# A change to a kernel

A Trainium2 kernel in raw Bass. Each change is traced through the code before it is run; then its result is given, and at the end why.

## The inputs

The reference program's inputs, by name, type and shape:

~~~text
x: float32 [16, 128, 256]
ctx_512: float32 [16, 128, 64]
L0_attn_Wk: float32 [256, 256]
L0_attn_bk: float32 [256]
L0_attn_Wv: float32 [256, 256]
L0_attn_bv: float32 [256]
L0_attn_Wr: float32 [256, 256]
L0_attn_br: float32 [256]
L0_attn_Wo: float32 [256, 256]
L0_attn_bo: float32 [256]
L0_attn_tmk: float32 [1, 1, 256]
L0_attn_tmv: float32 [1, 1, 256]
L0_attn_tmr: float32 [1, 1, 256]
L0_attn_time_decay: float32 [256]
L0_attn_time_first: float32 [256]
L0_ffn_rn_pre1: float32 [256]
L0_ffn_rn_pre2: float32 [256]
L0_ffn_rn_post1: float32 [256]
L0_ffn_rn_post2: float32 [256]
L0_ffn_rn_post: float32 [256]
L0_ffn_w_gate: float32 [256, 1024]
L0_ffn_w_up: float32 [256, 1024]
L0_ffn_w_down: float32 [1024, 256]
L0_ffn_router_w: float32 [256, 8]
L0_ffn_router_scale: float32 [256]
L0_ffn_per_expert_scale: float32 [8]
L0_ffn_we_gate: float32 [8, 256, 128]
L0_ffn_we_up: float32 [8, 256, 128]
L0_ffn_we_down: float32 [8, 128, 256]
L1_attn_Wq: float32 [2048, 256]
L1_attn_Wk: float32 [512, 256]
L1_attn_Wv: float32 [512, 256]
L1_attn_Wo: float32 [256, 2048]
L1_attn_qn_w: float32 [128]
L1_attn_kn_w: float32 [128]
L1_xattn_Wq: float32 [256, 256]
L1_xattn_Wkv_expand: float32 [512, 64]
L1_xattn_Wout: float32 [256, 256]
L1_ffn_w_gate: float32 [1024, 256]
L1_ffn_w_up: float32 [1024, 256]
L1_ffn_w_down: float32 [256, 1024]
~~~

## The kernel

This version passes the check below. Parts that the changes do not touch are left out, as marked.

~~~python
from contextlib import ExitStack
import numpy as np
import concourse.bass as bass
from concourse import mybir
ALU = mybir.AluOpType
ACT = mybir.ActivationFunctionType
AX = mybir.AxisListType
F32 = mybir.dt.float32
BF16 = mybir.dt.bfloat16
F32R = mybir.dt.float32r
P = 128
NB = 16
D = 256
KC = D // P
GB = 4
NG = NB // GB
BANK = 512
# ... lines 18 to 20 left out
ROW = P + 1
CHUNK = GB * ROW
Q_HEADS, KV_HEADS, HD = 32, 8, 8
# ... lines 24 to 42 left out
CONST = {}
# ... lines 44 to 51 left out
def need(engine, sem, count):
    if not isinstance(count, int) or count > 0:
        engine.wait_ge(sem, count)
class Own:
    def __init__(self, engine, sem):
        self.engine, self.sem, self.n = engine, sem, 0
# ... lines 58 to 61 left out
    def wait(self, n=None):
        self.engine.wait_ge(self.sem, self.n if n is None else n)
# ... lines 64 to 76 left out
def load(nc, net):
# ... lines 78 to 80 left out
    sp.dma_start(net.rows[:], dram["rows"]).then_inc(net.in_small, 16)
# ... lines 82 to 100 left out
def inverse_root(pool, own, out, value, scratch, scale, eps, half):
    own.wait(own.did(pool.tensor_scalar(scratch, value, scale, eps, ALU.mult, ALU.add)))
# ... lines 103 to 109 left out
    for first, end in ((0, head), (head, NB)):
        scale_of(pool, own, net, scratch, aggregated, ready, first, end)
def rwkv(nc, net, sem):
    with ExitStack() as ctx:
        def sb(name, shape, dt=F32):
            return ctx.enter_context(nc.sbuf_tensor(name, shape, dt))
# ... lines 116 to 128 left out
        ps = ctx.enter_context(nc.psum_tensor("rw_psum", [P, 8, BANK], F32))
# ... lines 130 to 135 left out
        turned = sem("rw_turned")
# ... lines 137 to 140 left out
        taken = sem("rw_taken")
# ... lines 142 to 154 left out
        def tokens(tile, back=0, c=None):
            rows = flat(tile).rearrange("p (g w) -> p g w", w=ROW)[:, :, 1 - back:ROW - back]
            return rows if c is None else rows[:, GB * c:GB * c + GB, :]
        def now(name, c=None):
            rows = state[name][:, 1:1 + KC * GB * ROW].rearrange("p (g w) -> p g w", w=ROW)[:, :, 1:ROW]
            return rows if c is None else rows[:, GB * c:GB * c + GB, :]
        def before(name, c=None):
# ... lines 162 to 164 left out
        def by_row(tile, c=None):
            rows = tile.rearrange("p c (j t) -> p (c j) t", t=P)
# ... lines 167 to 189 left out
        def _(pe):
            def turn(g):
# ... lines 192 to 197 left out
                mm.then_inc(turned, 1)
# ... lines 199 to 228 left out
            ident = net.const[:, CONST["ident"]]
# ... lines 230 to 243 left out
        def _(act):
            def pad_h(g):
                act.wait_ge(turned, g + 1)
# ... lines 247 to 250 left out
            def take(g, m):
                tile, func, bias, scale, read, times = (
# ... lines 253 to 257 left out
                for c in range(KC):
                    act.activation(tokens(tile, 0, c),
                                   ps[:, 2 + 2 * m + c, :].rearrange("p (j t) -> p j t", t=P),
                                   func, bias=bias(c), scale=scale).then_inc(taken, 1)
            def weigh(g, n, tile):
                act.wait_ge(exponent, 2 * 4 * g + 2 * (n + 1))
                act.activation(tokens(tile), tokens(tile), ACT.Exp).then_inc(weight, 1)
            act.wait_ge(net.in_small, 16 * 3)
            act.activation(exp_decay[:], net.fvec[:, DECAY:DECAY + KC], ACT.Exp).then_inc(decay_exp, 1)
# ... lines 267 to 281 left out
        def _(dve):
# ... lines 283 to 285 left out
            def normalise(g):
                need(dve, turned, g)
                for j in range(GB):
                    b = GB * g + j
                    h = dve.tensor_scalar(h_tok[:, j, :], net.x[:, b, :], net.mean_var[:, b, 0:1],
                                          net.rstd[:, bass.ds(b, 1)], ALU.subtract, ALU.mult)
                h.then_inc(normed, 1)
            def scan(g, more, first):
                dve.wait_ge(taken, 3 * KC * g + KC)
# ... lines 295 to 317 left out
                dve.wait_ge(taken, 3 * KC * g + 2 * KC)
# ... lines 319 to 331 left out
                dve.wait_ge(taken, 3 * KC * (g + 1))
# ... lines 333 to 389 left out
        last = isinstance(t, int) and t == NB - 1
# ... lines 391 to 399 left out
def pairs(engine, one, steps=NB):
# ... lines 401 to 407 left out
def earlier(t, s, u, n, units):
    return (t, s, u - n) if u >= n else (t - 1, 1 - s, u - n + units)
def gqa(nc, net, sem):
    U, RINGS, PTS = KV_HEADS, 4, 4
    VW = 32
    SCALE = float(HD) ** -0.5
# ... lines 414 to 423 left out
    with ExitStack() as ctx:
        def sb(name, shape, dt=F32):
            return ctx.enter_context(nc.sbuf_tensor(name, shape, dt))
# ... lines 427 to 429 left out
        kbd = sb("gq_keys_diagonal", [P, 2, U, 4, P], F32R)
        values = sb("gq_values", [P, 2, KV_HEADS, VW])
        weights, weights_t = sb("gq_weights", [P, RINGS, BANK]), sb("gq_weights_t", [P, PTS, BANK])
# ... lines 433 to 436 left out
        ps = ctx.enter_context(nc.psum_tensor("gq_psum", [P, 8, BANK], F32))
# ... lines 438 to 448 left out
        turned = sem("gq_turned")
        taken = sem("gq_taken")
        scored = sem("gq_scored")
        topped = sem("gq_topped")
        shifted = sem("gq_shifted")
        weighed = sem("gq_weighed")
# ... lines 455 to 482 left out
        def _(pool):
# ... lines 484 to 493 left out
            def split_h(t, s):
                h = h_tok[:, s].rearrange("p (u d) -> p u d", d=HD).unsqueeze(2).broadcast_to([P, U * 4, 2, HD])
                pool.wait_ge(normed, t + 1)
                if not (isinstance(t, int) and t == 0):
                    pool.wait_ge(turned, half(t - 1, 1) + 1)
# ... lines 499 to 527 left out
        def _(pe):
            ident = net.const[:, CONST["ident"]]
            def head(t, c):
# ... lines 531 to 535 left out
                mm.then_inc(turned, 1)
            def scores(t, s, u):
                if u % 4 == 0:
                    pe.wait_ge(taken, half(t, u // 4) + 1)
                if u == 0:
                    pe.wait_ge(keys_set[s], set_by(t, s))
                need(pe, shifted, U * t + u - 3)
                pe.matmul(ps[:, u % 4, :], h_t[:, s, u, :], kbd[:, s, u, :, :],
                          start=True, stop=True).then_inc(scored, 1)
            def turn(t, s, u):
                pe.wait_ge(weighed, U * t + u + 1)
# ... lines 547 to 550 left out
                mm.then_inc(turned, 1)
            def attend(t, s, u):
                pe.wait_ge(taken, unit(t, u) + 1)
                c, g = u // 4, 32 * (u % 4)
                if u == 0:
                    pe.wait_ge(values_in, t + 1)
                if u % 4 == 0:
                    need(pe, out_read, 2 * t + c - 1)
                pe.matmul(ps[g:g + VW, O + c, :], values[:, s, u, :], weights_t[:, u % PTS],
                          start=True, stop=True).then_inc(attended, 1)
            def turn_out(t, c):
                pe.wait_ge(out_taken, 2 * t + c + 1)
                for j in range(4):
                    mm = pe.transpose(ps[:, O + c, j * P:j * P + P], out_t[:, c, j * P:j * P + P], ident)
                mm.then_inc(out_turned, 1)
# ... lines 566 to 591 left out
        def _(act):
            def take_head(t, s, c):
                act.wait_ge(turned, half(t, c) + 1)
                need(act, scored, U * (t - 2) + 4 * c + 4)
                act.activation(h_t[:, s, 4 * c:4 * c + 4].rearrange("p u t -> p (u t)"), ps[:, bank(half, t, c), :],
                               ACT.Copy).then_inc(taken, 1)
            def weigh(t, u):
                act.wait_ge(shifted, U * t + u + 1)
                act.activation(weights[:, u % RINGS], weights[:, u % RINGS], ACT.Exp,
                               scale=SCALE).then_inc(weighed, 1)
            def take(t, s, u):
                act.wait_ge(turned, unit(t, u) + 1)
                need(act, attended, U * t + u - 3)
                act.activation(weights_t[:, u % PTS], ps[:, bank(unit, t, u), :],
                               ACT.Copy).then_inc(taken, 1)
            def take_out(t, c):
                act.wait_ge(attended, U * t + 4 * c + 4)
                need(act, out_turned, 2 * t + c - 1)
                act.activation(out_t[:, c], ps[:, O + c, :], ACT.Copy).then_inc(out_taken, 1)
# ... lines 611 to 627 left out
        def _(dve):
            def normalise(t, s):
                need(dve, h_split, t - 1)
                dve.tensor_scalar(h_tok[:, s, :], net.x[:, t, :], net.mean_var[:, t, 0:1],
                                  net.rstd[:, bass.ds(t, 1)], ALU.subtract, ALU.mult).then_inc(normed, 1)
            def rows(u):
                return ps[:, u % 4, :].rearrange("p (j t) -> p j t", t=P)
            def maximum(t, u):
                dve.wait_ge(scored, U * t + u + 1)
                need(dve, shifted, U * t + u - 3)
                dve.tensor_reduce(top[:, u % 4, :], rows(u), AX.X, ALU.max).then_inc(topped, 1)
            def shift(t, s, u):
                dve.wait_ge(topped, U * t + u + 1)
                if not (isinstance(t, int) and t == 0 and u < RINGS):
                    bt, _, bu = earlier(t, s, u, RINGS, U)
                    dve.wait_ge(turned, unit(bt, bu) + 1)
                dve.tensor_tensor(weights[:, u % RINGS].rearrange("p (j t) -> p j t", t=P), rows(u),
                                  wide(top[:, u % 4, :], [P, 4, P]), ALU.subtract).then_inc(shifted, 1)
# ... lines 646 to 676 left out
            dve.memset(kbd[:, 0].bitcast(F32), 0.0).then_inc(zeroed, 1)
            dve.wait_ge(rstd_ready, 1)
            normalise(0, 0)
            dve.memset(kbd[:, 1].bitcast(F32), 0.0).then_inc(zeroed, 1)
# ... lines 681 to 694 left out
def experts(nc, net, sem):
    STEPS = HC + EXPERTS
    with ExitStack() as ctx:
        def sb(name, shape, dt=F32):
            return ctx.enter_context(nc.sbuf_tensor(name, shape, dt))
# ... lines 700 to 716 left out
        ps = ctx.enter_context(nc.psum_tensor("ex_psum", [P, 8, BANK], F32))
# ... lines 718 to 721 left out
        turned = sem("ex_turned")
        taken = sem("ex_taken")
# ... lines 724 to 738 left out
        weighed = sem("ex_weighed")
# ... lines 740 to 754 left out
        def _(pool):
# ... lines 756 to 767 left out
            def normalise(g, n):
                pool.wait_ge(squared, 3 * GB * g + GB * (n + 1))
                link(pool.tensor_tensor(scratch3[:], squares[:, n], eps[:], ALU.add))
                pool.tensor_tensor(norm[:, n], scratch3[:], net.half[:, 0:GB], ALU.pow).then_inc(norm_ready, 1)
                own.again()
# ... lines 773 to 786 left out
        def _(pe):
            ident = net.const[:, CONST["ident"]]
            def turn(g):
# ... lines 790 to 794 left out
                mm.then_inc(turned, 1)
            def route(g):
                pe.wait_ge(taken, KC * (g + 1))
# ... lines 798 to 819 left out
            def down(g, q):
# ... lines 821 to 827 left out
                if q > HC + 1:
                    pe.wait_ge(weighed, EXPERTS * g + q - HC - 1)
                hi, lo, _ = parts(q)[2]
                for n, (h, w) in enumerate(((high, hi), (high, lo), (low, hi))):
                    if n == 2:
                        pe.wait_ge(low_ready, STEPS * g + q + 1)
                    for j in range(GB):
                        first = q >= HC or q == 0
                        mm = pe.matmul(ps[:, down_bank(q) + j // 2, (j % 2) * D:(j % 2) * D + D],
                                       h[:, q % 2, j * P:j * P + P], w,
                                       start=(first and n == 0 and j % 2 == 0), stop=(q >= HC - 1 and n == 2),
                                       skip_group_check=True)
# ... lines 840 to 852 left out
        def _(act):
            def take(g):
                act.wait_ge(turned, g + 1)
                need(act, up_full, STEPS * g)
                for c in range(KC):
                    act.activation(h_t[:, c, :], ps[:, c, :], ACT.Copy).then_inc(taken, 1)
# ... lines 859 to 870 left out
            def one(g, first, last):
                for q in range(STEPS):
# ... lines 873 to 881 left out
                    if q == 1:
                        act.wait_ge(logits_read, g + 1)
                        act.activation(prob[:], prob[:], ACT.Exp).then_inc(prob_ready, 1)
# ... lines 885 to 893 left out
            def mixture_squares(g):
                act.wait_ge(weighed, EXPERTS * (g + 1))
# ... lines 896 to 906 left out
        def _(dve):
# ... lines 908 to 910 left out
            def normalise(g):
                need(dve, turned, g)
                for j in range(GB):
                    b = GB * g + j
                    h = dve.tensor_scalar(h_tok[:, j, :], net.x[:, b, :], net.mean_var[:, b, 0:1],
                                          net.rstd[:, bass.ds(b, 1)], ALU.subtract, ALU.mult)
                h.then_inc(normed, 1)
# ... lines 918 to 961 left out
            def weigh(g, e):
                q = HC + e
                dve.wait_ge(down_done, STEPS * g + q + 1)
                if e > 0:
                    dve.wait_ge(weighed, EXPERTS * g + e)
# ... lines 967 to 976 left out
                w.then_inc(weighed, 1)
# ... lines 978 to 1039 left out
def windowed(nc, net, sem):
    PIECES = ["v", "k", "q0", "q1", "q2", "q3", "o0", "o1", "o2", "o3"]
    LOW_BY_DVE, LOW_BY_POOL = ["v", "k", "q0", "q1", "o2", "o3"], ["q2", "q3", "o0", "o1"]
    U = KVH
    ORDER = [("p", -1, 3), ("q", 0, 1), ("h", 1, 0), ("p", 0, 0), ("q", 0, 2), ("p", 0, 1),
# ... lines 1045 to 1047 left out
    def bank_of(what, g=0):
        return TR + next(i for i, (w, _, h) in enumerate(ORDER) if (w, h) == (what, g)) % 2
    def number(what, t, g=0):
        if what == "h" and isinstance(t, int) and t == 0:
            return 0
        if what == "q" and g >= 2 and isinstance(t, int) and t == NB - 1:
            return 6 * t + 2 + g
        return 6 * t + {"h": -2, "k": 1, "q": (2, 3, 5, 6)[g]}[what]
    with ExitStack() as ctx:
        def sb(name, shape, dt=F32):
            return ctx.enter_context(nc.sbuf_tensor(name, shape, dt))
# ... lines 1059 to 1064 left out
        weights, weights_t = sb("wi_weights", [P, 2, 4, P]), sb("wi_weights_t", [P, 2, BANK])
# ... lines 1066 to 1070 left out
        sums, scale = sb("wi_sums", [P, 3, 4]), sb("wi_scale", [P, 5, 4])
# ... lines 1072 to 1075 left out
        mask, ident_b = sb("wi_mask", [P, 4, P], BF16), sb("wi_ident", [P, P], BF16)
        ps = ctx.enter_context(nc.psum_tensor("wi_psum", [P, 8, BANK], F32))
# ... lines 1078 to 1086 left out
        proj_taken = sem("wi_proj_taken")
# ... lines 1088 to 1092 left out
        turned = sem("wi_turned")
# ... lines 1094 to 1096 left out
        scored = sem("wi_scored")
        bias_ready = sem("wi_bias")
        weighed = sem("wi_weighed")
# ... lines 1100 to 1131 left out
        def _(pool):
# ... lines 1133 to 1158 left out
            def normalise(t, g):
                pool.wait_ge(inverted, U * t + g + 1)
                pool.tensor_tensor(weights[:, g % 2], weights[:, g % 2], wide(inverse[:, g % 2], [P, 4, P]),
                                   ALU.mult).then_inc(normalised, 1)
# ... lines 1163 to 1185 left out
        def _(pe):
            ident = net.const[:, CONST["ident"]]
            def turn_h(t, s):
                pe.wait_ge(normed, t + 1)
                need(pe, turned_p_taken, U * (t - 1))
                for c in range(KC):
                    mm = pe.transpose(ps[:, bank_of("h"), c * P:c * P + P], h_tok[:, s, c * P:c * P + P], ident)
                mm.then_inc(turned, 1)
            def turn_heads(what, t, g):
                pe.wait_ge(rotated, of_five(what, t, g) + 1)
                if what == "k":
                    pe.wait_ge(turned_taken, number("q", t - 1, 3) + 1 if not (isinstance(t, int) and t == 0) else 1)
                elif g == 0:
                    need(pe, turned_p_taken, U * (t - 1) + 3)
                elif g == 2 and isinstance(t, int) and t == NB - 1:
                    pe.wait_ge(turned_p_taken, U * t)
                elif g == 2:
                    pe.wait_ge(turned_taken, number("h", t + 1) + 1)
                    pe.wait_ge(h_low_ready, t + 2)
                else:
                    pe.wait_ge(turned_taken, number("q", t, g - 1) + 1)
                for j in range(4):
                    mm = pe.transpose(ps[:, bank_of(what, g), j * P:j * P + P], straight[:, slot(what, g), j, :], ident)
                mm.then_inc(turned, 1)
            def turn_weights(t, g):
                pe.wait_ge(normalised, U * t + g + 1)
                if g == 3:
                    pe.wait_ge(turned_taken, (number("k", t + 1) + 1) if not (isinstance(t, int) and t == NB - 1)
                               else number("q", t, 3) + 1)
                elif g == 0:
                    pe.wait_ge(turned_taken, number("q", t, 1) + 1)
                else:
                    pe.wait_ge(turned_p_taken, U * t + g)
                for j in range(4):
                    mm = pe.transpose(ps[:, bank_of("p", g), j * P:j * P + P], weights[:, g % 2, j, :], ident)
                mm.then_inc(turned_p, 1)
# ... lines 1222 to 1226 left out
            def project(what, t, s, g):
                n = of_six(what, t, g)
                need(pe, proj_taken, n - 1)
                if what == "v":
                    pe.wait_ge(turned_taken, number("h", t) + 1)
                    pe.wait_ge(h_low_ready, t + 1)
                name = f"q{g}" if what == "q" else what
                if isinstance(t, int) and t == 0:
# ... lines 1235 to 1241 left out
            def scores(t, s, g):
                if g == 0:
                    pe.wait_ge(turned_taken, number("k", t) + 1)
                pe.wait_ge(turned_taken, number("q", t, g) + 1)
                need(pe, weighed, 4 * (U * t + g - 1))
                bank = ps[:, SC + g % 2, :]
                pe.matmul(bank, ident_b[:], mask.rearrange("p j t -> p (j t)"), start=True, stop=False,
                          skip_group_check=True)
                for j in range(4):
                    mm = pe.matmul(bank[:, j * P:j * P + P], q_t[:, g % 2, j, :], k_t[:, s, g, :],
                                   start=False, stop=(j == 3), skip_group_check=True)
                mm.then_inc(scored, 1)
            def attend(t, s, g):
                pe.wait_ge(turned_p_taken, U * t + g + 1)
                need(pe, attended_taken, U * t + g)
                need(pe, out_low_ready, U * t + g)
                pe.matmul(ps[:, AV, :], values[:, s, g * DH:g * DH + DH], weights_t[:, g % 2],
                          start=True, stop=True).then_inc(attended, 1)
            def project_out(t, g):
# ... lines 1261 to 1264 left out
                if isinstance(t, int) and t == 0:
                    split(f"o{g}")
                hi, lo = piece(w_high, f"o{g}"), piece(w_low, f"o{g}")
                for n, (out, w) in enumerate(((out_high, hi), (out_high, lo), (out_low, hi))):
                    for j in range(4):
                        mm = pe.matmul(ps[:, OUT, 0:D], out[:, g % 2, j, :], w[:, j, :],
                                       start=(g == 0 and n == 0 and j == 0), stop=(g == 3 and n == 2 and j == 3),
                                       skip_group_check=True)
                mm.then_inc(output, 1)
            def one(t, s, first, last):
                for g in range(U):
# ... lines 1276 to 1279 left out
                    scores(t, s, g)
# ... lines 1281 to 1283 left out
                    if g > 0 or not first:
                        pt, _, pg = earlier(t, s, g, 1, U)
                        turn_weights(pt, pg)
                    if g > 1 or not first:
                        pt, _, pg = earlier(t, s, g, 2, U)
                        project_out(pt, pg)
                    if g > 0 or not first:
                        attend(*earlier(t, s, g, 1, U))
                    if g < 3:
                        turn_heads("q", t, g + 1)
                    elif not last:
                        turn_heads("k", t + 1, 0)
                        turn_heads("q", t + 1, 0)
                    if g == 0 and not last:
                        turn_h(t + 1, 1 - s)
            turn_h(0, 0)
# ... lines 1300 to 1305 left out
            turn_weights(NB - 1, 3)
            project_out(NB - 1, 2)
            attend(NB - 1, 1, 3)
            project_out(NB - 1, 3)
        @block.scalar
        def _(act):
            def take(what, t, s, g):
                act.wait_ge(projected, of_six(what, t, g) + 1)
                bank = ps[:, PJ + of_six(what, 0, g) % 2, :]
                if what == "v":
                    need(act, attended, U * (t - 1))
                    act.activation(values[:, s], bank, ACT.Copy).then_inc(proj_taken, 1)
# ... lines 1318 to 1324 left out
                act.activation(raw[:, at].rearrange("p j d -> p (j d)"), bank, ACT.Copy).then_inc(proj_taken, 1)
                act.wait_ge(proj_taken, of_six(what, t, g) + 1)
# ... lines 1327 to 1330 left out
            def take_turned(what, t, s, g=0):
                act.wait_ge(turned, number(what, t, g) + 1)
                bank = ps[:, bank_of(what, g), :]
# ... lines 1334 to 1338 left out
                need(act, scored, U * (t - 1) if what == "k" else U * t + g - 1)
                tile = k_t[:, s] if what == "k" else q_t[:, g % 2]
                act.activation(tile.rearrange("p j t -> p (j t)"), bank, ACT.Copy).then_inc(turned_taken, 1)
            def weigh(t, g):
                w = U * t + g
                act.wait_ge(bias_ready, w + 1)
                need(act, turned_p, w - 1)
                need(act, inverted, w - 1)
                for j in range(4):
                    act.activation(weights[:, g % 2, j, :], ps[:, SC + g % 2, j * P:j * P + P], ACT.Exp,
                                   bias=bias[:, g % 2, j:j + 1], scale=scale[:, g, j:j + 1],
                                   accum_out=total[:, g % 2, j:j + 1]).then_inc(weighed, 1)
# ... lines 1351 to 1355 left out
            def one(t, s, first, last):
                for g in range(U):
                    for item in ahead(t, s, g, last):
                        take(*item)
                    weigh(t, g)
                    if g > 0 or not first:
                        pt, _, pg = earlier(t, s, g, 1, U)
# ... lines 1363 to 1365 left out
                    elif not last:
# ... lines 1367 to 1384 left out
        def _(dve):
# ... lines 1386 to 1388 left out
            def normalise(t, s):
                if not (isinstance(t, int) and t < 2):
                    dve.wait_ge(turned, number("h", t - 2) + 1)
                dve.tensor_scalar(h_tok[:, s, :], net.x[:, t, :], net.mean_var[:, t, 0:1],
                                  net.rstd[:, bass.ds(t, 1)], ALU.subtract, ALU.mult).then_inc(normed, 1)
            def split_h(t, s):
                dve.wait_ge(turned_taken, number("h", t) + 1)
                need(dve, projected, of_six("q", t - 2, 3) + 1)
                dve.tensor_tensor(h_low[:, s].rearrange("p c t -> p (c t)"), ps[:, bank_of("h"), 0:D],
# ... lines 1398 to 1405 left out
            def rotate(what, t, s, g):
# ... lines 1407 to 1416 left out
                if what == "k":
                    need(dve, turned, number("k", t - 1) + 1)
                elif g >= 2:
                    dve.wait_ge(turned, number("q", t, g - 2) + 1)
                elif not (isinstance(t, int) and t == 0):
                    dve.wait_ge(turned, number("q", t - 1, g + 2) + 1)
# ... lines 1423 to 1430 left out
            def maximum(t, g):
                dve.wait_ge(scored, U * t + g + 1)
                own.did(dve.tensor_reduce(top[:, g % 2], ps[:, SC + g % 2, :].rearrange("p (j t) -> p j t", t=P),
                                          AX.X, ALU.max))
            def shift(t, g):
# ... lines 1436 to 1438 left out
                need(dve, weighed, 4 * (w - 1))
                dve.scalar_tensor_tensor(bias[:, g % 2], top[:, g % 2], -1.0, scale[:, g], ALU.mult,
                                         ALU.mult).then_inc(bias_ready, 1)
            def take_weights(t, g):
                w = U * t + g
                dve.wait_ge(turned_p, w + 1)
                need(dve, attended, w - 1)
                dve.tensor_copy(weights_t[:, g % 2], ps[:, bank_of("p", g), :]).then_inc(turned_p_taken, 1)
            def invert(t, g):
                w = U * t + g
                dve.wait_ge(weighed, 4 * (w + 1))
# ... lines 1450 to 1456 left out
            def one(t, s, first, last):
                for g in range(U):
                    if g == 0 and not last:
                        normalise(t + 1, 1 - s)
                    maximum(t, g)
                    if g > 0 or not first:
                        pt, _, pg = earlier(t, s, g, 1, U)
                        take_weights(pt, pg)
# ... lines 1465 to 1473 left out
                    if g > 0 or not first:
                        pt, _, pg = earlier(t, s, g, 1, U)
# ... lines 1476 to 1481 left out
            normalise(0, 0)
# ... lines 1483 to 1487 left out
            for name, row, factor in (("q", "L1_attn_qn_w", 1.0), ("k", "L1_attn_kn_w", float(DH) ** 0.5)):
                w = net.rows[:, ROWS[row]]
# ... lines 1490 to 1502 left out
            dve.tensor_copy(ident_b[:], net.const[:, CONST["ident"]]).then_inc(tables_ready, 1)
            dve.tensor_copy(mask[:], net.const[:, CONST["window"]].unsqueeze(1)
# ... lines 1505 to 1507 left out
            for name in LOW_BY_DVE[4:]:
                take_low(dve, name, low_dve)
            pairs(dve, one)
            take_weights(NB - 1, 3)
            split_out(NB - 1, 3)
            finish(NB - 1)
# ... lines 1514 to 1520 stand in the diff
    def number(what, t, u=0):
        if what == "h":
            return 0 if isinstance(t, int) and t == 0 else 5 * t - 4
        return 5 * t + 2 + u - (isinstance(t, int) and t == NB - 1)
    def begun(t, n):
        return not (isinstance(t, int) and t < n)
    with ExitStack() as ctx:
        def sb(name, shape, dt=F32):
            return ctx.enter_context(nc.sbuf_tensor(name, shape, dt))
        h_tok, h_t = sb("cr_h_tok", [P, 2, D]), sb("cr_h_t", [P, KC, P])
# ... lines 1531 to 1537 stand in the diff
        scratch = sb("cr_scratch", [P, NB])
        mask, ident_b = sb("cr_mask", [P, 4, P], BF16), sb("cr_ident", [P, P], BF16)
        ps = ctx.enter_context(nc.psum_tensor("cr_psum", [P, 8, BANK], F32))
        aggregated = sem("cr_aggregated")
        rstd_ready = sem("cr_rstd")
        tables_ready = sem("cr_tables")
        values_set = sem("cr_values_set")
        context_in = [sem(f"cr_context_in{s}") for s in range(2)]
        normed = sem("cr_normed")
        turned = sem("cr_turned")
        taken = sem("cr_taken")
        projected = sem("cr_projected")
        proj_taken = sem("cr_proj_taken")
        spread = sem("cr_spread")
        scored = sem("cr_scored")
        shifted = sem("cr_shifted")
        weighed = sem("cr_weighed")
# ... lines 1555 to 1571 left out
        def _(pool):
# ... lines 1573 to 1577 left out
            def one(t, s, first, last):
                pool.wait_ge(proj_taken, 2 * t + 1)
                need(pool, scored, U * (t - 1))
                for c in range(KC):
                    pool.tensor_tensor(kbd[:, s, c], qk[:, s, 1, c:c + 1, :].broadcast_to([P, 2, P]),
                                       wide(net.const[:, CONST["half"]], [P, 2, P]), ALU.mult).then_inc(spread, 1)
# ... lines 1584 to 1598 left out
        def _(pe):
            ident = net.const[:, CONST["ident"]]
            def turn_h(t, s):
                pe.wait_ge(normed, t + 1)
                if begun(t, 2):
                    pe.wait_ge(taken, number("p", t - 2, 2) + 1)
                for c in range(KC):
                    mm = pe.transpose(ps[:, bank_of("h"), c * P:c * P + P], h_tok[:, s, c * P:c * P + P], ident)
                mm.then_inc(turned, 1)
# ... lines 1608 to 1613 stand in the diff
                pe.wait_ge(taken, number("h", t) + 1)
                for oc in range(KC):
                    for c in range(KC):
                        mm = pe.matmul(ps[:, PJ, oc * P:oc * P + P], net.xwq[:, c, oc * P:oc * P + P], h_t[:, c, :],
                                       start=(c == 0), stop=(c == KC - 1))
                mm.then_inc(projected, 1)
            def project_v(t, s):
# ... lines 1621 to 1649 stand in the diff
                if u == 0:
                    pe.wait_ge(proj_taken, 2 * t + 2)
                    need(pe, out_taken, t)
                for i in range(4):
                    c, j = i // 2, i % 2
                    mm = pe.matmul(ps[32 * i:32 * i + VW, AV, u * P:u * P + P], values[:, s, 8 * c + 2 * u + j, :],
                                   weights_t[:, u, i * P:i * P + P], start=True, stop=True)
# ... lines 1657 to 1671 stand in the diff
                mm.then_inc(out_f_turned, 1)
            def project_out(t):
                pe.wait_ge(out_f_taken, t + 1)
# ... lines 1675 to 1699 stand in the diff
            project_v(0, 0)
# ... lines 1701 to 1713 stand in the diff
        @block.scalar
        def _(act):
            def take_h(t):
                act.wait_ge(turned, number("h", t) + 1)
                need(act, projected, 2 * t - 1)
                act.activation(h_t.rearrange("p c t -> p (c t)"), ps[:, bank_of("h"), 0:D],
                               ACT.Copy).then_inc(taken, 1)
            def take_projected(t, s, n):
                act.wait_ge(projected, 2 * t + n + 1)
                if n == 0:
                    need(act, scored, U * (t - 1))
                    need(act, spread, KC * (t - 1))
                    act.activation(qk[:, s].rearrange("p m c t -> p (m c t)"), ps[:, PJ, :],
                                   ACT.Copy).then_inc(proj_taken, 1)
                else:
# ... lines 1729 to 1737 stand in the diff
                act.activation(weights_t[:, u], ps[:, bank_of("p", u), :], ACT.Copy).then_inc(taken, 1)
            def take_out(t):
                act.wait_ge(attended, U * (t + 1))
                need(act, out_turned, t)
                act.activation(out_t[:], ps[:, AV, :], ACT.Copy).then_inc(out_taken, 1)
            def take_out_f(t):
                act.wait_ge(out_f_turned, t + 1)
# ... lines 1745 to 1773 stand in the diff
        def _(dve):
            own = Own(dve, own_dve)
            def link(instruction):
                own.wait(own.did(instruction))
            def normalise(t, s):
                if begun(t, 2):
                    dve.wait_ge(turned, number("h", t - 2) + 1)
                dve.tensor_scalar(h_tok[:, s, :], net.x[:, t, :], net.mean_var[:, t, 0:1],
                                  net.rstd[:, bass.ds(t, 1)], ALU.subtract, ALU.mult).then_inc(normed, 1)
            def shift(t, s, u):
# ... lines 1784 to 1792 stand in the diff
                heads = ps[:, bank_of("o"), :].rearrange("p (h v) -> p h v", v=VW)
                link(dve.reciprocal(rsum[:], heads[:, :, XHD]))
                need(dve, out_f_turned, t)
                by_unit = ps[:, bank_of("o"), :].rearrange("p (u c j v) -> p c u j v", u=U, c=KC, v=VW)
                shares = rsum.rearrange("p (u c j) -> p c u j", u=U, c=KC)
                for c in range(KC):
                    dve.tensor_tensor(out[:, c], by_unit[:, c, :, :, 0:XHD], wide(shares[:, c], [P, U, 2, XHD]),
                                      ALU.mult).then_inc(out_ready, 1)
            def finish(t):
                dve.wait_ge(result, t + 1)
                dve.tensor_tensor(net.x[:, t, :], net.x[:, t, :], ps[:, PJ, 0:D], ALU.add).then_inc(added, 1)
# ... lines 1804 to 1813 stand in the diff
                        divide(t - 1)
                own.again()
            aggregate(dve, net, aggregated)
            dve.wait_ge(rstd_ready, 1)
            normalise(0, 0)
            dve.tensor_copy(ident_b[:], net.const[:, CONST["ident"]]).then_inc(tables_ready, 1)
            dve.tensor_copy(mask[:], net.const[:, CONST["causal"]].unsqueeze(1)
# ... lines 1821 to 1826 left out
def silu_ffn(nc, net, sem):
    with ExitStack() as ctx:
        def sb(name, shape, dt=F32):
            return ctx.enter_context(nc.sbuf_tensor(name, shape, dt))
        h_tok = sb("ff_h_tok", [P, GB, D])
        h_high, h_low = sb("ff_h_high", [P, KC, GB * P], F32R), sb("ff_h_low", [P, KC, GB * P], F32R)
        gated = sb("ff_gated", [P, 2, BANK])
        high, low = sb("ff_hidden_high", [P, 2, BANK], F32R), sb("ff_hidden_low", [P, 2, BANK], F32R)
        scratch = sb("ff_scratch", [P, NB])
        ps = ctx.enter_context(nc.psum_tensor("ff_psum", [P, 8, BANK], F32))
# ... lines 1837 to 1840 left out
        turned = sem("ff_turned")
# ... lines 1842 to 1863 left out
        def _(pe):
            ident = net.const[:, CONST["ident"]]
            def turn(g):
                pe.wait_ge(normed, g + 1)
                need(pe, h_split, 2 * KC * g)
                for c in range(KC):
                    for j in range(GB):
                        mm = pe.transpose(ps[:, TURN + c, j * P:j * P + P], h_tok[:, j, c * P:c * P + P], ident)
                mm.then_inc(turned, 1)
# ... lines 1873 to 1885 left out
            def down(g, q):
# ... lines 1887 to 1889 left out
                for n, (h, w) in enumerate(((high, net.down1_high), (high, net.down1_low),
# ... lines 1891 to 1893 left out
                    for j in range(GB):
                        mm = pe.matmul(ps[:, DOWN + j // 2, (j % 2) * D:(j % 2) * D + D],
                                       h[:, q % 2, j * P:j * P + P], w[:, q, :],
                                       start=(q == 0 and n == 0 and j % 2 == 0),
                                       stop=(q == HC - 1 and n == 2), skip_group_check=True)
# ... lines 1899 to 1911 left out
        def _(act):
            def take(g):
                act.wait_ge(turned, g + 1)
# ... lines 1915 to 1930 left out
        def _(dve):
            def normalise(g):
                need(dve, turned, g)
                for j in range(GB):
                    b = GB * g + j
                    h = dve.tensor_scalar(h_tok[:, j, :], net.x[:, b, :], net.mean_var[:, b, 0:1],
                                          net.rstd[:, bass.ds(b, 1)], ALU.subtract, ALU.mult)
                h.then_inc(normed, 1)
# ... lines 1939 to 1944 left out
            def one(g, first, last):
# ... lines 1946 to 1950 left out
                for q in range(HC):
# ... lines 1952 to 1961 left out
                    if q == 2 and not last:
                        normalise(g + 1)
            aggregate(dve, net, aggregated)
            dve.wait_ge(rstd_ready, 1)
            normalise(0)
# ... lines 1967 to 1969 left out
def decoder(nc, dram):
    with ExitStack() as ctx:
        def sb(name, shape, dt=F32):
            return ctx.enter_context(nc.sbuf_tensor(name, shape, dt))
# ... lines 1974 to 1980 left out
        net.fvec, net.rows, net.const = sb("fvec", [P, KC * len(FVEC)]), sb("rows", [P, ROWS_N]), sb("const", [P, CONST_N])
# ... lines 1982 to 2014 left out
def constants():
    const = np.zeros((P, CONST_N), np.float32)
    p = np.arange(P)
    const[:, CONST["ident"]] = np.eye(P)
# ... lines 2019 to 2030 left out
def laid_out(inputs):
# ... lines 2032 to 2036 left out
    return {
# ... lines 2038 to 2041 left out
        "rows": np.broadcast_to(np.concatenate([a[n] for n in ROWS]), (P, ROWS_N)),
# ... lines 2043 to 2067 left out
~~~

## The check

Each version is built for the chip and then run in the instruction-level simulator with its race detector on. The run must end, and the outputs must be finite and agree with the reference within bounds. A version can fail by a data race, a semaphore race, a deadlock, NaN or inf, wrong values, a read of memory that it has not written, or a refusal by the build. The simulator fills memory that was never written with NaN and refuses most reads of bytes that still belong to an earlier tile.

## Change 1, to the kernel above

~~~diff
--- before.py
+++ after.py
@@ -1514,7 +1514,7 @@
 def cross(nc, net, sem):
     U, VW = 4, 32
     SCALE = float(XHD) ** -0.5
-    ORDER = [("p", 2), ("p", 3), ("h", 0), ("p", 0), ("p", 1), ("o", 0)]
+    ORDER = [("p", 0), ("p", 1), ("p", 2), ("p", 3), ("h", 0), ("o", 0)]
     TR, AV, PJ = 4, 6, 7
     def bank_of(what, u=0):
         return TR + ORDER.index((what, u)) % 2
@@ -1531,7 +1531,7 @@
         context = sb("cr_context", [CTX, 2, P])
         qk, kbd = sb("cr_qk", [P, 2, 2, KC, P]), sb("cr_keys_diagonal", [P, 2, KC, 2, P])
         values = sb("cr_values", [P, 2, XHEADS, VW])
-        weights, weights_t = sb("cr_weights", [P, U, BANK]), sb("cr_weights_t", [P, U, BANK])
+        weights, weights_t = sb("cr_weights", [P, 2, U, BANK]), sb("cr_weights_t", [P, U, BANK])
         top, out_t = sb("cr_top", [P, 2, 4]), sb("cr_out_t", [P, BANK])
         rsum, out = sb("cr_rsum", [P, XHEADS]), sb("cr_out", [P, KC, U, 2, XHD])
         out_f = sb("cr_out_f", [P, KC, P])
@@ -1608,6 +1608,7 @@
             def project_qk(t, s):
                 pe.wait_ge(context_in[s], (t - s) * 8 + 16)
                 need(pe, added, t - 2)
+                need(pe, proj_taken, 2 * t)
                 for oc in range(KC):
                     pe.matmul(ps[:, PJ, D + oc * P:D + oc * P + P], net.xwkv[:, oc * P:oc * P + P],
                               context[:, s, :], start=True, stop=True)
@@ -1621,29 +1622,30 @@
                 pe.wait_ge(proj_taken, 2 * t + 1)
                 pe.matmul(ps[:, PJ, 0:D], context[:, s, :], net.xwkv[:, D:2 * D],
                           start=True, stop=True).then_inc(projected, 1)
-            def scores(t, s, u):
-                if u == 0:
-                    pe.wait_ge(spread, KC * (t + 1))
-                need(pe, shifted, U * (t - 1) + u + 1)
-                g = 32 * u
-                pe.matmul(ps[:, u, :], ident_b[:], mask.rearrange("p j t -> p (j t)"), start=True, stop=False,
-                          skip_group_check=True)
-                for c in range(KC):
-                    mm = pe.matmul(ps[:, u, c * D:c * D + D], qk[g:g + 32, s, 0, c, :], kbd[g:g + 32, s, c, :, :],
-                                   start=False, stop=True, skip_group_check=True)
-                mm.then_inc(scored, 1)
+            def scores(t, s):
+                pe.wait_ge(spread, KC * (t + 1))
+                for u in range(U):
+                    need(pe, shifted, U * (t - 1) + u + 1)
+                    pe.matmul(ps[:, u, :], ident_b[:], mask.rearrange("p j t -> p (j t)"), start=True, stop=False,
+                              skip_group_check=True)
+                for c in range(KC):
+                    for u in range(U):
+                        g = 32 * u
+                        mm = pe.matmul(ps[:, u, c * D:c * D + D], qk[g:g + 32, s, 0, c, :], kbd[g:g + 32, s, c, :, :],
+                                       start=False, stop=True, skip_group_check=True)
+                        if c == KC - 1:
+                            mm.then_inc(scored, 1)
             def turn_weights(t, s, u):
                 pe.wait_ge(weighed, U * t + u + 1)
-                if u == 3:
+                if u == 0:
+                    pe.wait_ge(taken, number("h", t + 1) + 1 if not (isinstance(t, int) and t == NB - 1)
+                               else number("p", t - 1, 2) + 1)
+                elif u == 1:
                     need(pe, out_ready, KC * t)
-                elif u == 2:
-                    pe.wait_ge(taken, number("p", t, 1) + 1)
-                elif u == 0:
-                    need(pe, taken, number("p", t - 1, 3) + 1)
                 else:
-                    pe.wait_ge(taken, number("p", t, 0))
+                    pe.wait_ge(taken, number("p", t, u - 2) + 1)
                 for j in range(4):
-                    mm = pe.transpose(ps[:, bank_of("p", u), j * P:j * P + P], weights[:, u, j * P:j * P + P], ident)
+                    mm = pe.transpose(ps[:, bank_of("p", u), j * P:j * P + P], weights[:, s, u, j * P:j * P + P], ident)
                 mm.then_inc(turned, 1)
             def attend(t, s, u):
                 pe.wait_ge(taken, number("p", t, u) + 1)
@@ -1657,15 +1659,14 @@
                 mm.then_inc(attended, 1)
             def turn_out(t):
                 pe.wait_ge(out_taken, t + 1)
-                pe.wait_ge(taken, number("p", t + 1, 0) + 1 if not (isinstance(t, int) and t == NB - 1)
-                           else number("p", t, 3) + 1)
+                pe.wait_ge(taken, number("p", t, 3) + 1)
                 for u in range(U):
                     mm = pe.transpose(ps[:, bank_of("o"), u * P:u * P + P], out_t[:, u * P:u * P + P], ident)
                 mm.then_inc(out_turned, 1)
             def turn_out_f(t):
                 pe.wait_ge(out_ready, KC * (t + 1))
                 pe.wait_ge(proj_taken, 2 * (t + 3) if not (isinstance(t, int) and t >= NB - 2) else 2 * NB)
-                if isinstance(t, int) and t == NB - 1:
+                if isinstance(t, int) and t >= NB - 2:
                     pe.wait_ge(added, t)
                 for c in range(KC):
                     mm = pe.transpose(ps[:, PJ, c * P:c * P + P], out.rearrange("p c u j d -> p c (u j d)")[:, c, :], ident)
@@ -1675,25 +1676,35 @@
                 for c in range(KC):
                     mm = pe.matmul(ps[:, PJ, 0:D], out_f[:, c, :], net.xwout[:, c, :], start=(c == 0), stop=(c == KC - 1))
                 mm.then_inc(result, 1)
+            def finish_weights(t, s, between=None):
+                turn_weights(t, s, 0)
+                turn_weights(t, s, 1)
+                if begun(t, 1):
+                    project_out(t - 1)
+                attend(t, s, 0)
+                turn_weights(t, s, 2)
+                attend(t, s, 1)
+                turn_weights(t, s, 3)
+                attend(t, s, 2)
+                if between is not None:
+                    between()
+                attend(t, s, 3)
             def one(t, s, first, last):
-                for u in range(U):
-                    scores(t, s, u)
-                    if u >= 2 or not first:
-                        turn_weights(*earlier(t, s, u, 2, U))
-                    if u == 1 and not last:
-                        turn_h(t + 1, 1 - s)
-                    if u == 3 and not first:
-                        turn_out(t - 1)
-                    if u >= 3 or not first:
-                        attend(*earlier(t, s, u, 3, U))
-                    if u == 0 and begun(t, 2):
-                        turn_out_f(t - 2)
-                    if u == 1 and begun(t, 2):
-                        project_out(t - 2)
-                    if u == 2 and not last:
-                        project_qk(t + 1, 1 - s)
-                    if u == 3 and not last:
-                        project_v(t + 1, 1 - s)
+                scores(t, s)
+                if begun(t, 2):
+                    turn_out_f(t - 2)
+                if first:
+                    turn_h(t + 1, 1 - s)
+                elif last:
+                    finish_weights(t - 1, 1 - s)
+                else:
+                    finish_weights(t - 1, 1 - s, lambda: turn_h(t + 1, 1 - s))
+                if not last:
+                    project_qk(t + 1, 1 - s)
+                if not first:
+                    turn_out(t - 1)
+                if not last:
+                    project_v(t + 1, 1 - s)
             pe.wait_ge(net.in_late, 16 * 6)
             turn_h(0, 0)
             project_qk(0, 0)
@@ -1701,13 +1712,8 @@
             pe.wait_ge(tables_ready, 2)
             pairs(pe, one)
             t, s = NB - 1, 1
-            turn_weights(t, s, 2)
-            attend(t, s, 1)
             turn_out_f(t - 1)
-            turn_weights(t, s, 3)
-            attend(t, s, 2)
-            project_out(t - 1)
-            attend(t, s, 3)
+            finish_weights(t, s)
             turn_out(t)
             turn_out_f(t)
             project_out(t)
@@ -1729,9 +1735,9 @@
                     need(act, attended, U * (t - 1))
                     act.activation(values[:, s, :, 0:XHD], ps[:, PJ, 0:D].rearrange("p (h d) -> p h d", d=XHD),
                                    ACT.Copy).then_inc(proj_taken, 1)
-            def weigh(t, u):
+            def weigh(t, s, u):
                 act.wait_ge(shifted, U * t + u + 1)
-                act.activation(weights[:, u], weights[:, u], ACT.Exp, scale=SCALE).then_inc(weighed, 1)
+                act.activation(weights[:, s, u], weights[:, s, u], ACT.Exp, scale=SCALE).then_inc(weighed, 1)
             def take_weights(t, s, u):
                 act.wait_ge(turned, number("p", t, u) + 1)
                 need(act, attended, U * (t - 1) + u + 1)
@@ -1745,29 +1751,31 @@
                 act.activation(out_f.rearrange("p c t -> p (c t)"), ps[:, PJ, 0:D],
                                ACT.Copy).then_inc(out_f_taken, 1)
             def one(t, s, first, last):
+                if begun(t, 2):
+                    take_out_f(t - 2)
                 for u in range(U):
-                    if u >= 2 or not first:
-                        take_weights(*earlier(t, s, u, 2, U))
-                    weigh(t, u)
-                    if u == 1 and not last:
+                    if not first:
+                        if u < 2:
+                            take_weights(t - 1, 1 - s, 2 * u)
+                            take_weights(t - 1, 1 - s, 2 * u + 1)
+                        if u == 3:
+                            take_out(t - 1)
+                    if u == 2 and not last:
                         take_h(t + 1)
-                    if u == 0 and begun(t, 2):
-                        take_out_f(t - 2)
-                    if u == 2 and not first:
-                        take_out(t - 1)
-                    if u == 2 and not last:
+                    if u == 3 and not last:
                         take_projected(t + 1, 1 - s, 0)
-                    if u == 3 and not last:
-                        take_projected(t + 1, 1 - s, 1)
+                    weigh(t, s, u)
+                if not last:
+                    take_projected(t + 1, 1 - s, 1)
             take_h(0)
             take_projected(0, 0, 0)
             act.wait_ge(values_set, 2)
             take_projected(0, 0, 1)
             pairs(act, one)
             t, s = NB - 1, 1
-            take_weights(t, s, 2)
             take_out_f(t - 1)
-            take_weights(t, s, 3)
+            for u in range(U):
+                take_weights(t, s, u)
             take_out(t)
             take_out_f(t)
         @block.vector
@@ -1784,9 +1792,9 @@
                 dve.wait_ge(scored, U * t + u + 1)
                 rows = ps[:, u, :].rearrange("p (j t) -> p j t", t=P)
                 link(dve.tensor_reduce(top[:, u % 2, :], rows, AX.X, ALU.max))
-                if begun(t, 1):
-                    dve.wait_ge(turned, number("p", t - 1, u) + 1)
-                dve.tensor_tensor(weights[:, u].rearrange("p (j t) -> p j t", t=P), rows,
+                if begun(t, 2):
+                    dve.wait_ge(turned, number("p", t - 2, u) + 1)
+                dve.tensor_tensor(weights[:, s, u].rearrange("p (j t) -> p j t", t=P), rows,
                                   wide(top[:, u % 2, :], [P, 4, P]), ALU.subtract).then_inc(shifted, 1)
             def divide(t):
                 dve.wait_ge(out_turned, t + 1)
@@ -1804,10 +1812,10 @@
                 dve.wait_ge(added, t + 1)
                 own.did(dve.bn_stats(net.stats[:, t, :], net.x[:, t, :]))
             def one(t, s, first, last):
+                if not last:
+                    normalise(t + 1, 1 - s)
                 for u in range(U):
                     shift(t, s, u)
-                    if u == 0 and not last:
-                        normalise(t + 1, 1 - s)
                     if u == 1 and begun(t, 2):
                         finish(t - 2)
                     if u == 3 and not first:
~~~

### Trace

1. Hunks in diff order, all in `cross`.
 - `ORDER`: with `TR = 4`, p0, p2 and h now map to bank 4; p1, p3 and o map to bank 5.
 - `weights` becomes `[P, 2, U, BANK]`, adding 8 KiB per partition.
 - `project_qk` gains `need(pe, proj_taken, 2 * t)`, bank 7 (PJ).
 - `scores(t, s)` covers four units, c outside u, banks 0 to 3; `scored` is raised at c = 1.
 - `turn_weights` gets new waits on `taken` and `out_ready`, and an `s` index.
 - `turn_out` waits for p3 of its own t; `turn_out_f` adds `added` for t >= 14.
 - `finish_weights` and PE `one` are new, and so is the PE tail.
 - ACT: `weigh` takes s; `one` and the tail are reordered.
 - DVE: `shift` waits on p of t-2; `normalise` moves to the front of `one`.

2. Does `number` still match the order of `turned`? The formula gives h(0)=0, then h(t)=5t-4 and p(t,u)=5t+2+u, less 1 at t=15. PE issues h0 (0), h1 in `one(0)` (1), p(0,0..3) in `one(1)` (2..5), then `between` turns h2 (6). At t=14: p(13)=67..70, h15=71. At t=15 only p(14)=72..75. The tail gives p(15)=76..79. Every index matches. ACT raises `taken` as h0, h1, then p0,p1 at u=0, p2,p3 at u=1, and h(t+1) at u=2: the same sequence. `take_out` and `take_projected` use other semaphores.

3. Bank 4 order is p0(t), p2(t), h(t+2), p0(t+1). p2 waits `number("p", t, 0) + 1`. `turn_h(t+2)` waits `number("p", t, 2) + 1`. p0(t+1) waits `number("h", t+2) + 1`. In the tail p0(15) waits p(14,2)+1=75, the last reader of bank 4. For h1, PE had already waited for `taken` of h0 in `project_qk(0)`. Closed.

4. Bank 5 order is p1(t), p3(t), o(t), p1(t+1). p3 waits for p1 taken. `turn_out(t)` waits `number("p", t, 3) + 1`. p1(t+1) waits `out_ready` at KC*(t+1), both multiplies of `divide(t)`, which follow the reciprocal reading the same bank. `divide` uses `bank_of("o")`, which stays bank 5.

5. Scores: could the interleaving break accumulation? Each mask matmul has `start=True` in its own bank u and clears only that bank. The later `start=False` matmuls find the mask bits set on all 512 columns and add. Unit u reads rows 32u..32u+31, so different row tiles are active together; the Trainium skill (PSUM) forbids different row tiles in one bank at a time. Here row tile u writes only bank u, and c=0 and c=1 of one u share a row tile. Each mask waits `shifted` at 4(t-1)+u+1, so DVE has left that bank. The skill's TensorE page says matmuls complete in program order, so `scored` = 4t+u+1 means both c parts of unit u are done. Correct.

6. Bank 7. In `one(t)` the order is out_f turn(t-2), project_out(t-2), qk(t+1), v(t+1).
 - `turn_out_f(t-2)` waits `proj_taken` 2(t+1): v(t) is taken.
 - `project_out(t-2)` waits `out_f_taken` t-1.
 - `project_qk(t+1)` waits `added` t-1, so `finish(t-2)` has read, and `proj_taken` 2t+2.
 - v(t+1) waits `proj_taken` 2t+3.
 For t=0, qk(1) waits `proj_taken` 2, v(0) taken. In `one(1)` qk(2) waits 4. At the end no qk stands between project_out(13) and `turn_out_f(14)`; the new `added` >= 14 covers that. `turn_out_f(15)` waits 15. `turn_out_f(13)` follows v(15) with `proj_taken` 32. No hole.

7. SBUF reuse. `weights[:, s, u]` of t is rewritten over t-2; DVE waits `number("p", t-2, u) + 1`, and that transpose had waited for `weighed`. `finish_weights(t-1, 1-s)` reads the other slot, and the tail uses s=1 for t=15. `weights_t[:, u]`: ACT's `need(act, attended, U * (t - 1) + u + 1)` still fits. `values[:, 1-s]` is rewritten for t+1 while attend(t-1) reads that slot: `need(act, attended, U * (t - 1))` becomes 4t, all of t-1. `qk` slot 1-s is guarded by `scored` 4t and `spread` 2t. `h_t`: `take_h(t+1)` needs `projected` 2t+1, the qk(t) increment. `h_tok`: `normalise(t+1)` waits for the turn of h(t-1). All hold.

8. AV bank: attend(t,0) waits `out_taken` t and `proj_taken` 2t+2; `take_out(t-1)` waits `attended` 4t. `out_t` is guarded by `out_turned`.

9. Deadlock, middle step t. ACT begins with `take_out_f(t-2)`. PE must pass scores(t), whose `spread` depends on `proj_taken` 2t+1, raised by ACT in step t-1, and `shifted` 4t, raised by DVE in step t-1. `turn_out_f(t-2)` needs divide(t-2), at the end of DVE step t-1, fed by turn_out(t-2) in PE step t-1. PE then turns p0, p1; ACT takes both; PE runs project_out(t-2), attend 0, p2, attend 1, p3. Nothing before p3 needs more than p0 to p1 taken. ACT's weigh(t,0) needs only scores and DVE `shift(t, s, 0)`, which waits for p(t-2).

10. Continuing: DVE finish(t-2) after shift 1 needs project_out(t-2), reached above. ACT takes p2, p3; PE does attend 2, turn_h(t+1) with `normed` t+2 from the front of DVE `one(t)`; attend 3. ACT takes h(t+1), weighs 2 from shift 2. PE does qk(t+1) once h(t+1) is taken. ACT take_out(t-1) lets turn_out(t-1) go, take_projected(t+1, n=0) lets v(t+1) go; weigh 3 needs shift 3, before DVE's divide(t-1). Divide needs `out_turned` t and `out_f_turned` t-1, both issued in PE step t. No cycle.

11. First step: PE does scores(0), h1, qk(1), v(1); ACT weighs 0, 1, takes h1, weighs 2, takes qk(1), weighs 3, takes v(1). Consistent. `finish_weights(0)` skips `project_out` through `begun(0, 1)`.

12. Tail: turn_out_f(14) needs `out_ready` 30 and `added` 14, both raised by DVE `one(15)`. ACT begins with take_out_f(14), then p0..p3. project_out(14) follows p1. turn_out(15) waits `out_taken` 16; turn_out_f(15) needs divide(15) and finish(14). Those DVE tail lines are left out, yet their inputs, turn_out(15) and project_out(14), are already issued by PE, so either order serves.

13. Symbolic t: the body of `pairs` is left out. `begun(t, 2)` is true for any symbolic t, and the kernel already calls `turn_out_f(t - 2)` under it, which fits a symbolic range from 2. The special values 14 and 15 reach `turn_out_f` from integer tail code.

14. Space and shapes: the growth is 8 KiB; the total cannot be formed. The large visible `cross` tiles (weights 16, weights_t 8, qk 4, kbd 4, values 4 KiB) stay below the 32 KiB `kbd` plus 16 KiB of weights in `gqa`. `weights[:, s, u]` is a two-dimensional [P, 512] view, legal in the rearrange and the activation. All printed callers of `weigh` and `turn_weights` pass s.

15. Weighing: no fault appears. The riskiest access is the succession on bank 7 between project_out(13) and the transpose of out(14), closed by `if isinstance(t, int) and t >= NB - 2` with `pe.wait_ge(added, t)`. The interleaved scores rest on each row tile owning its own bank. Remaining doubt lies in the omitted context loads and DVE tail. The forecast is a pass.

Verdict before the run: it passes the check (chance of passing: 91 in 100).

### Result

The version passed the check. It also gave the right result on a Trainium2 chip.

## Why change 1 passed

A near version failed with a data race:

~~~text
PsumBankConflict: PSUM bank conflict (core 0): PE WRITE(cr_psum) and the earlier Activation READ(cr_psum) both use PSUM bank 7, partitions 0-31, and nothing orders them: the earlier instruction is Activation instruction #1218 and engine PE is only synchronized with Activation instructions through #1217.
Prior Instruction I-10143 : ACT Activation wait:S[cr_projected]>=2 out=[dt.float32@cr_values_set:[[1024, 128], [32, 16], [1, 16]]] in=[dt.float32@cr_psum_set+3584:[[4096, 128], [1, 256]], 0, 1, 0] func=ActivationFunctionType.Copy  update:S[cr_proj_taken]++1
[cut]
~~~

From that version to this one:

~~~diff
--- before.py
+++ after.py
@@ -1609,4 +1609,5 @@
                 pe.wait_ge(context_in[s], (t - s) * 8 + 16)
                 need(pe, added, t - 2)
+                need(pe, proj_taken, 2 * t)
                 for oc in range(KC):
                     pe.matmul(ps[:, PJ, D + oc * P:D + oc * P + P], net.xwkv[:, oc * P:oc * P + P],
~~~

The narrow place is bank 7 (`PJ`) in the first step. `project_v(0, 0)` leaves v(0) there and ACT's `take_projected(0, 0, 1)` reads it. PE then runs `scores(0)`, `turn_h(1)` and `project_qk(1)`. Before that block writes bank 7, only `need(pe, proj_taken, 2 * t)`, here a wait for 2, covers the second take. The wait on `taken` for h(1) stands after the `xwkv` matmuls.

The near version lacks that line. Its message names an ACT Copy that waits `cr_projected` >= 2, reads 256 columns from +3584 (7 x 512) and raises `cr_proj_taken`: the take of v(0). PE was synchronized only through #1217. The PE instruction is not printed; likely it is the first `xwkv` matmul. That one writes from column `D`, so the columns are disjoint, but the bank is shared. The deciding rule is in the message and in the Trainium skill's PSUM page: two engines may not touch one bank and quadrant at once.

In the earlier kernel, `turn_weights(0, s, 0)` ran before `project_qk(1)` and waited on `weighed` >= 1. ACT raises that after its take of v(0). Moving the weight turns a step later removed this cover. From t = 2, `turn_out_f(t - 2)` already waits for `proj_taken` 2t + 2.

The trace in hindsight. The forecast was right. Step 6 decided it: "For t=0, qk(1) waits `proj_taken` 2, v(0) taken" is exactly the access that the near version left open. Step 15 named another succession on bank 7, project_out(13) to the transpose of out(14), as the riskiest; its guard is present.

Recounted: p(14) at 72 to 75, p(15) at 76 to 79, `added` >= 14 from finish(13), 8 KiB of growth. Step 12 rested on left-out DVE tail lines and step 13 on the unseen body of `pairs`; the pass settles both for this kernel, as it does the space left open in step 14.

To carry over. When work that waited on another engine moves to a later step, check for the first trip whether that wait also ordered a PSUM bank's reader before the bank's next matmul, even one to other columns, and whether an explicit wait now stands before that matmul.
